# Transformer block: cross-attention, quantised feed-forward, top-two mixture of experts

A Trainium2 kernel in raw Bass, and a series of changes to it. Each change is traced through the code, then its result is given.

The kernel runs a pipelined attention and feed-forward part over the batch, sorting the token rows by expert into `xe_d` on the way, and then works through `TILES` tiles of 128 rows. For each tile the sync engine loads one of four `xt` slots, and the tensor engine transposes it. The scalar engine evacuates the transpose, the first product is passed through ReLU into `hbT`, and a second product follows. The vector engine copies the chosen expert's weights, adds `b2r` and extracts the row numbers into `row_out`, by which the gpsimd queue scatters `ye` to `ye_d`. Semaphores that count tiles (`xT_out`, `h_out`, `hbT_in`, `y_out`, `ye_in`, `out_id`, `ye_st0` to `ye_st3`) order the engines, and each slot index is the tile number modulo the slot count.

## The inputs

The reference program's inputs, by name, type and shape:

~~~text
x: float32 [32, 128, 128]
ctx_2048: float32 [32, 77, 256]
mask_BxS2_if0: int32 [32, 77]
g_xattn: float32 [2]
g_ffn: float32 [2]
L0_xattn_Wq: float32 [128, 1024]
L0_xattn_Wkv: float32 [256, 2048]
L0_xattn_null_kv: float32 [2, 64]
L0_xattn_Wout: float32 [1024, 128]
L0_xattn_ln_scale: float32 [128]
L0_xattn_ln_bias: float32 [128]
L0_ffn_w1: float32 [512, 128]
L0_ffn_conv_w: float32 [512, 1, 3]
L0_ffn_conv_b: float32 [512]
L0_ffn_w2: float32 [128, 512]
L1_xattn_W_in: float32 [128, 128]
L1_xattn_b_in: float32 [128]
L1_xattn_g_res: float32 [128]
L1_xattn_g_init: float32 [256]
L1_ffn_Wg: float32 [128, 8]
L1_ffn_W1: float32 [8, 128, 512]
L1_ffn_b1: float32 [8, 512]
L1_ffn_W2: float32 [8, 512, 128]
L1_ffn_b2: float32 [8, 128]
~~~

## The kernel

This version passes the check below. Parts that the changes do not touch are left out, as marked.

~~~python
from contextlib import ExitStack
import numpy as np
import concourse.bass as bass
from concourse import mybir
F32 = mybir.dt.float32
F32R = mybir.dt.float32r
BF16 = mybir.dt.bfloat16
I32 = mybir.dt.int32
U32 = mybir.dt.uint32
ALU = mybir.AluOpType
ACT = mybir.ActivationFunctionType
AX = mybir.AxisListType
MAGIC = 1.5 * 2.0**23
LN_EPS = 1e-5
XATTN_EPS = 1e-6
QUANT_FLOOR = 1e-5
PATCH_CLIP = 65536.0
def need(eng, sem, count):
    if isinstance(count, int) and count <= 0:
        return
    eng.wait_ge(sem, count)
def chain(eng, sem, count):
    done = [0]
    def link(ins, wait=need):
        done[0] += 1
        ins.then_inc(sem, 1)
        wait(eng, sem, count + done[0])
    return link
def build(nc, a, out):
    B, S, D = a["x"].shape
    J, C = a["ctx_2048"].shape[1:]
    INNER = a["L0_xattn_Wq"].shape[1]
    DH = a["L0_xattn_null_kv"].shape[1]
    H = INNER // DH
    F = a["L0_ffn_w1"].shape[0]
    E = a["L1_ffn_Wg"].shape[1]
    FF = a["L1_ffn_W1"].shape[2]
    assert S == 128 and D == 128 and C == 256 and DH == 64 and B % 4 == 0
    GB = 4
    NG = B // GB
    QH = H // 4
    JN = J + 1
    CC = C // 128
    FC = F // 128
    FFC = FF // 128
    SCALE = DH**-0.5
    CAP = B * S + 128
    TILES = 2 * B * S // 128 + E
    PADS = 2 * E
    DX = D + 1
    POWERS = 12
    CT_LAST = 4 * (NG - 2) + 3 + 8 + 1
# ... lines 53 to 57 left out
    with ctx:
        def sb(name, shape, dtype=F32):
            return ctx.enter_context(nc.sbuf_tensor(name, shape, dtype))
        def sem(name):
            return ctx.enter_context(nc.semaphore(name))
        x_res = sb("x_res", [128, B, D])
        G = sb("G", [128, 2, GB, H, JN])
# ... lines 65 to 108 left out
        V = sb("V", [JN, 2, H, DH + 1])
# ... lines 110 to 128 left out
        pick = sb("pick", [J, S])
        xs = sb("xs", [128, 2, 2, DX])
        result_row = sb("result_row", [128, B, 2])
        xsT = sb("xsT", [128, S])
# ... lines 133 to 153 left out
        row_f = sb("row_f", [128, 2])
        row_out = sb("row_out", [128, 4, 1], U32)
        pad_row = sb("pad_row", [1, E], I32)
        tile_no = sb("tile_no", [1, TILES])
        tile_at = sb("tile_at", [1, 2, TILES], I32)
        n_rows = sb("n_rows", [1, 4, E])
        best_all = sb("best_all", [128, B, 2])
# ... lines 161 to 163 left out
        def part(n):
            taken[0] += n
            assert taken[0] <= 2 * GB * H * JN
            return flat[:, taken[0] - n:taken[0]]
        wq = part(INNER)
        wk = part(CC * INNER).rearrange("p (c n) -> p c n", c=CC)
# ... lines 170 to 175 left out
        w2t = part(F // 2).bitcast(BF16)
        eW1 = flat[:, 0:E * (FF + FFC)].rearrange("p (e f) -> p e f", e=E)
        b2r = flat[:, E * (2 * FF + FFC):E * (2 * FF + FFC + D)].rearrange("p (e d) -> p e d", e=E)
        eW2 = flat[:, E * (FF + FFC):E * (2 * FF + FFC)].rearrange("p (e c d) -> p e c d", e=E, c=FFC)
        wv = ffn[:, :, :].rearrange("p (c a) n -> p c (a n)", c=CC)
        eq = attnT[:, :, :, :].rearrange("p a c s -> p (a c s)")[:, 0:16 * J].bitcast(BF16).rearrange(
            "p (t j) -> p t j", t=32)
        at_most = ffn[0:1, :, :].rearrange("p a n -> p (a n)")[:, 0:TILES * E].rearrange("p (t e) -> p t e", e=E)
        at_most_n = ffn[0:1, :, :].rearrange("p a n -> p (a n)")[:, TILES * E:2 * TILES * E].rearrange("p (t e) -> p t e", e=E)
        tile_f = ffn[0:1, :, :].rearrange("p a n -> p (a n)")[:, 2 * TILES * E:2 * TILES * E + 6 * TILES].rearrange("p (i t) -> p i t", i=6)
        len_i = sb("len_i", [128, J], I32)
        len_f = sb("len_f", [128, J])
        len_sum = sb("len_sum", [128, J])
        len_wrap = sb("len_wrap", [128, J])
        token_no = sb("token_no", [128, 32])
        edge = sb("edge", [128, 32])
        edges = sb("edges", [B, S])
        edge_sum = sb("edge_sum", [B, S])
        zero_row = sb("zero_row", [128, 128])
        plug = sb("plug", [B, S], BF16)
        with ExitStack() as first:
            def weights(name, shape):
                return first.enter_context(nc.sbuf_tensor(name, shape, F32R))
            A_hi = weights("A_hi", [128, CC, H, D])
            A_lo = weights("A_lo", [128, CC, H, D])
            wv_hi = weights("wv_hi", [128, CC, INNER])
        w1_now = sb("w1_now", [128, 4, FF + FFC])
        xt = sb("xt", [128, 4, DX])
        xtT = sb("xtT", [128, 2, 128])
        w2_now = sb("w2_now", [128, 2, FFC, D])
        hbT = sb("hbT", [128, 4, FFC, 128])
        ye = sb("ye", [128, 4, D])
        pads = sb("pads", [128, PADS, DX])
        yg = pads[:, :, :].rearrange("p t d -> p (t d)")[:, 0:4 * GB * D].rearrange("p (i b k d) -> p i b k d", i=2, b=GB, k=2)
        bank = [ctx.enter_context(nc.psum_tensor(f"bank{i}", [128, 512], F32)) for i in range(8)]
        SC, PT, AV, YH, GC, VO, T1, T2 = bank
        edge_d = nc.dram_tensor("edge_d", (B, S), F32, kind="Internal").ap()
        xe_d = nc.dram_tensor("xe_d", (E * CAP + 128 * E, DX), F32, kind="Internal").ap()
        ye_d = nc.dram_tensor("ye_d", (2 * B * S + 128 * PADS, D), F32, kind="Internal").ap()
        plug_d = nc.dram_tensor("plug_d", (B, S), BF16, kind="Internal").ap()
        ld_names = ["wq", "wk", "x0", "x1", "wv", "wout", "len", "small", "row", "edge", "plug_st", "plug", "moe"]
        ld = {n: sem(f"loaded_{n}") for n in ld_names}
        ld_rows = [sem(f"loaded_rows{i}") for i in range(2)]
# ... lines 219 to 230 left out
        gates_ready = sem("gates_ready")
        shift_ready = sem("shift_ready")
        main_ready = sem("main_ready")
        names = """s_done pT_done av_done oT_done G_done V_done xT_done conv_done qT_done w2_done hT_done
            T3_done L1_done T4_done gate_done dep_done cT_done y_done
            exp_ready oT_ready pT_ready G_ready xThi_ready T3_ready cThi_ready hT_ready tanh_ready qT_ready xsT_ready
            norm_ready sub_ready V_ready h1_ready h3_ready xTlo_ready cTlo_ready pick_ready conv_ready z_ready
            xq_ready x3_ready x4_ready xs_ready hp_ready dep_ready gate_taken y_taken x2_ready
            st1 st2 st3 st4 sty stc rs1 rs2 rs3 rs4 rsy rsc q_ready xb_ready cv_ready
            c_soft c_norm c_y c_st c_h2 c_conv c_gate c_pool1 c_pool2 c_pool3 c_pool4 c_pooly c_poolc
            g_exp stored c_moe moe_sum mask_ready pos_done pos_taken row_ready so_far_ready c_row
            scattered0 scattered1 n_done rows_known tiles_known padded xt_in0 xt_in1 xt_in2 xt_in3 xT_out xT_in
            h_out w1_in w2_in hbT_in y_out ye_in ye_st0 ye_st1 ye_st2 ye_st3 pads_ready id_ready out_id got0 got1""".split()
        m = {n: sem(n) for n in names}
        raw_sem = [sem(f"raw_{n}") for n in ("y", "x", "x2", "x3", "x4", "c")]
        def valid(b, n=B):
            return not isinstance(b, int) or 0 <= b < n
        def apart(eng, sem, count):
            if isinstance(count, int) and count <= 0:
                return
            if not isinstance(count, int):
                at = counts[eng.engine]
                eng.reg_mov(at, count)
                count = at
            eng.wait_ge(main_ready, 1)
            eng.wait_ge(sem, count)
        def pad_experts(eng, experts):
            eng.wait_ge(m["rows_known"], 1)
            for e in experts:
                at = eng.value_load(pad_row[0:1, e:e + 1], min_val=0, max_val=E * CAP - 128)
                eng.dma_start(xe_d[bass.ds(at, 128), :], pads[:, e, :]).then_inc(m["padded"], 16)
        def expert(eng, i, j):
            at = tile_at[0:1, 1, i:i + 1] if isinstance(i, int) else tile_at[0:1, 1, bass.ds(i, 1)]
            e = eng.value_load(at, min_val=0, max_val=E - 1)
            eng.reg_mov(experts[eng.engine][j % 4], e)
            return e
        def expert_before(eng, j, lag):
            return eng.snap(experts[eng.engine][(j - lag) % 4], min_val=0, max_val=E - 1)
        def G_banks(g):
            return (GC, SC, PT, AV) if isinstance(g, int) and g < 0 else (GC,)
        def upto(n, last):
            return min(n, last) if isinstance(n, int) else n
        def back(b, q, k, d):
            return b + (q - d) // 4, (q - d) % 4, (k + (q - d) // 4) % 4
        def program(eng, slot):
            def group(g):
                for j in range(16):
                    slot(g, j // 4, j % 4, 4 * g + j // 4, 16 * g + j)
            for g in (-2, -1, 0, 1):
                group(g)
            with eng.Fori(2, NG - 1) as g:
                group(g)
            for g in (NG - 1, NG):
                group(g)
        counts = {e.engine: e.alloc_register(f"count_{i}") for i, e in enumerate((nc.vector, nc.gpsimd))}
        experts = {e.engine: [e.alloc_register(f"expert_{i}_{j}") for j in range(4)]
                   for i, e in enumerate((nc.vector,))}
        block = ctx.enter_context(nc.Block())
        SMALL = 17
        LEN_LOADS = 4
        NULL_LOADS = 4
        @block.sync
        def _(sp):
            kv = a["L0_xattn_Wkv"].rearrange("(c p) n -> p c n", p=128)
            sp.dma_start(rows[:, 0, :], a["ctx_2048"][0]).then_inc(ld_rows[0], 16)
            sp.dma_start(wq, a["L0_xattn_Wq"]).then_inc(ld["wq"], 16)
            sp.dma_start(wk, kv[:, :, 0:INNER]).then_inc(ld["wk"], 16)
            sp.dma_start(wv, kv[:, :, INNER:2 * INNER]).then_inc(ld["wv"], 16)
            nk = a["L0_xattn_null_kv"]
# ... lines 300 to 332 left out
            def slot(g, k, q, b, s):
                if q == 0:
                    if not isinstance(b, int) or 0 <= b + 9 < CT_LAST:
                        need(sp, m["cT_done"], b + 8)
                        sp.dma_start(rows[:, (k + 1) % 2, :], a["ctx_2048"][(b + 9) % B]).then_inc(ld_rows[(k + 1) % 2], 16)
                    if valid(b - 1):
                        need(sp, m["hp_ready"], b - 2)
                        sp.dma_start(patch[:, (k + 1) % 2, :], a["ctx_2048"][b - 1]).then_inc(ld_patch[(k + 1) % 2], 16)
# ... lines 341 to 343 left out
            sp.wait_ge(m["s_done"], 4 * B)
            sp.dma_start(eW1[:, :, 0:FF], a["L1_ffn_W1"].rearrange("e p f -> p e f")).then_inc(ld["moe"], 16)
            sp.dma_start(eW2, a["L1_ffn_W2"].rearrange("e (c p) d -> p e c d", p=128)).then_inc(ld["moe"], 16)
            sp.dma_start(b2r, a["L1_ffn_b2"].partition_broadcast(128)).then_inc(ld["moe"], 16)
            for e in range(E):
                sp.dma_start(eW1[:, e, FF:FF + FFC], a["L1_ffn_b1"][e].rearrange("(c p) -> p c", p=128),
                             allow_slow_non_contiguous=True).then_inc(ld["moe"], 16)
            sp.wait_ge(m["pads_ready"], 2)
            sp.dma_start(xe_d[E * CAP:E * CAP + 128 * E, :].rearrange("(t p) d -> p t d", p=128), pads[:, E:PADS, :])\
                .then_inc(m["padded"], 16)
            pad_experts(sp, range(0, E // 2))
            for i in range(2):
                sp.wait_ge(m[f"scattered{i}"], 16 * B)
            sp.wait_ge(m["tiles_known"], 1)
            sp.wait_ge(m["padded"], 16 * (E + 1))
            def load_tile(u, j):
                at = sp.value_load(tile_at[0:1, 0, bass.ds(4 * u + j, 1)], min_val=0, max_val=E * CAP + 128 * (E - 1))
                need(sp, m["xT_out"], 4 * u - 3 + j)
                need(sp, m["out_id"], 4 * u - 3 + j)
                sp.dma_start(xt[:, j, :], xe_d[bass.ds(at, 128), :]).then_inc(m[f"xt_in{j}"], 16)
            for j in range(4):
                load_tile(0, j)
            with sp.Fori(1, TILES // 4) as u:
                for j in range(4):
                    load_tile(u, j)
            out_v = out.rearrange("(t b) s d -> t s b d", b=GB)
            with sp.Fori(0, NG) as t:
                sp.wait_ge(m["moe_sum"], 2 * GB * (t + 1))
                sp.dma_start(out_v[t], x_res[:, bass.ds(GB * t, GB), :]).then_inc(m["stored"], 16)
            sp.wait_ge(m["stored"], 16 * NG)
        @block.gpsimd
        def _(pool):
            pool.memset(nullk[:, :], 0.0).then_inc(prep_pool, 1)
            pool.memset(V[:, :, :, :], 1.0).then_inc(prep_pool, 1)
            pool.memset(ident[:, :], 0.0).then_inc(prep_pool, 1)
            pool.memset(ones[:, :], 1.0).then_inc(prep_pool, 1)
            pool.memset(half[:, :], -0.5).then_inc(prep_pool, 1)
# ... lines 381 to 407 left out
            step(pool.iota(result_row[:, :, :], pattern=[[2 * S, B], [1, 2]], base=0, channel_multiplier=2,
                           allow_small_or_imprecise_dtypes=True))
            step(pool.iota(tile_no[:, :], pattern=[[1, TILES]], base=0, channel_multiplier=0,
                           allow_small_or_imprecise_dtypes=True))
            def rstd(b, var, root, ready, sem_c, src, eps, stat):
                apart(pool, stat, b + 1)
                step = chain(pool, sem_c, b)
                step(pool.tensor_scalar(var[:, :], src, eps, None, ALU.add))
                pool.tensor_tensor(root[:, :], var[:, :], half[0:root.shape[0], :], ALU.pow).then_inc(ready, 1)
            def slot(g, k, q, b, s):
                if isinstance(b, int) and b == B + 1 and q == 0:
                    pool.wait_ge(m["V_done"], 4 * B)
                    pool.wait_ge(m["G_done"], 16 * NG)
                    pool.memset(pads[:, :, :], 0.0).then_inc(m["pads_ready"], 1)
                    pool.wait_ge(m["pads_ready"], 1)
                    pool.iota(pads[:, :, D], pattern=[[128, PADS]], base=2 * B * S, channel_multiplier=1,
                              allow_small_or_imprecise_dtypes=True).then_inc(m["pads_ready"], 1)
                if q == 0:
                    if valid(b - 2):
# ... lines 427 to 465 left out
                if q == 3 and valid(b - 4):
                    apart(pool, m["id_ready"], b - 3)
                    apart(pool, m["row_ready"], b - 3)
                    for i in range(2):
# ... lines 470 to 475 left out
            def put(u, j):
                i = 4 * u + j
                apart(pool, m["ye_in"], i + 1)
                apart(pool, m["out_id"], i + 1)
                pool.indirect_dma_start(ye_d, bass.IndirectOffsetOnAxis(ap=row_out[:, j, :], axis=0), ye[:, j, :], None)\
                    .then_inc(m[f"ye_st{j}"], 16)
            for j in range(4):
                put(0, j)
            with pool.Fori(1, TILES // 4) as u:
                for j in range(4):
                    put(u, j)
            for j in range(4):
                pool.wait_ge(m[f"ye_st{j}"], 16 * (TILES // 4))
        JOBS = 21
        A_JOBS = range(6, 14)
        TAP_JOBS = range(17, 20)
        def a_job(n):
            r = (n - 6) % 4
            return (n - 6) // 4, 8 * (r // 2) + r % 2
        def low_parts(n):
            return sum(j in A_JOBS or j in TAP_JOBS for j in range(n))
        @block.tensor
        def _(pe):
# ... lines 499 to 548 left out
            def split3(o, w_hi, w_lo, x_hi, x_lo, first, last):
                pe.matmul(o, w_lo, x_hi, start=first, stop=False)
                pe.matmul(o, w_hi, x_lo, start=False, stop=False)
                return pe.matmul(o, w_hi, x_hi, start=False, stop=last)
            def slot(g, k, q, b, s):
# ... lines 554 to 559 left out
                if valid(s - 2, 4 * B):
# ... lines 561 to 570 left out
                    mm.then_inc(m["av_done"], 1)
                if isinstance(s, int) and s == 0:
                    pe.wait_ge(m["G_ready"], 16)
                if valid(b):
# ... lines 575 to 638 left out
                if q == 1:
                    if valid(b - 4):
                        need(pe, m["xsT_ready"], b - 3)
                        pe.matmul(T2[:, 0:E], xsT[:, :], w_gate[:, :], start=True, stop=True).then_inc(m["gate_done"], 1)
                    if not isinstance(b, int) or 0 <= b + 8 < CT_LAST:
                        need(pe, ld_rows[k % 2], 16 * (2 * g + (k + 8) // 2 + 1))
                        need(pe, m["y_taken"], b - 1)
# ... lines 646 to 678 left out
                    t = s - 3
                    bt, qt, kt = back(b, q, k, 3)
                    need(pe, m["norm_ready"], t + 1)
                    need(pe, m["oT_ready"], t)
                    need(pe, m["V_ready"], upto(s + 5, 4 * B))
                    for i in range(2):
                        mm = pe.transpose(VO[:, 256 + 128 * i:384 + 128 * i], attn[:, qt % 2, 128 * i:128 * i + 128], ident[:, :])
                    mm.then_inc(m["oT_done"], 1)
            program(pe, slot)
            pe.wait_ge(m["so_far_ready"], B)
            pe.wait_ge(m["pos_taken"], B)
            pe.matmul(AV[:, 264:264 + E], ones_bf[:, :], so_far[:, :], start=True, stop=True).then_inc(m["n_done"], 1)
            pe.wait_ge(ld["moe"], 16 * (3 + E))
            pe.wait_ge(m["tiles_known"], 1)
            def transpose_rows(i, j):
                pe.wait_ge(m[f"xt_in{j % 4}"], 4 * (i - j % 4) + 16)
                need(pe, m["xT_in"], i - 1)
                pe.transpose(bank[j % 2][:, 0:128], xt[:, j % 4, 0:D], ident[:, :]).then_inc(m["xT_out"], 1)
            def tile(i, j, n=TILES):
                if valid(i, n):
                    pe.wait_ge(m["xT_in"], i + 1)
                    pe.wait_ge(m["w1_in"], i + 1)
                    need(pe, m["hbT_in"], i - 1)
                    for c in range(FFC):
                        mm = pe.matmul(bank[2 + j % 2][:, 128 * c:128 * c + 128], w1_now[:, j % 4, 128 * c:128 * c + 128],
                                       xtT[:, j % 2, :], start=True, stop=True)
                    mm.then_inc(m["h_out"], 1)
                if valid(i + 1, n):
                    transpose_rows(i + 1, j + 1)
                if valid(i - 2, n):
                    pe.wait_ge(m["hbT_in"], i - 1)
                    pe.wait_ge(m["w2_in"], i - 1)
                    need(pe, m["ye_in"], i - 3)
                    for c in range(FFC):
                        mm = pe.matmul(bank[6 + j % 2][:, 0:D], hbT[:, (j + 2) % 4, c, :], w2_now[:, j % 2, c, :], start=(c == 0), stop=(c == FFC - 1))
                    mm.then_inc(m["y_out"], 1)
            transpose_rows(0, 0)
            for j in range(4):
                tile(j, j)
            with pe.Fori(1, TILES // 4 - 1) as u:
                for j in range(4):
                    tile(4 * u + j, j)
            for j in range(6):
                tile(TILES - 4 + j, j)
        @block.scalar
        def _(act):
            for i in range(LEN_LOADS):
                act.dma_start(len_i[B * i:B * i + B, :], a["mask_BxS2_if0"]).then_inc(ld["len"], 16)
            act.dma_start(w1, a["L0_ffn_w1"].rearrange("(c p) d -> p c d", p=128)).then_inc(ld["small"], 16)
            act.dma_start(w2, a["L0_ffn_w2"]).then_inc(ld["small"], 16)
            for n in range(JOBS):
                b8 = bank[n % 8]
                act.wait_ge(prep_pe, n + 1)
                if n < 2:
                    ins = act.activation(wqT[:, 4 * n:4 * n + 4, :].rearrange("p h d -> p (h d)"), b8[:, :], ACT.Copy, scale=SCALE)
                elif n < 6:
                    ins = act.activation(wkT[:, 2 * (n - 2):2 * (n - 2) + 2, :].rearrange("p h c -> p (h c)"), b8[:, :], ACT.Copy)
                elif n < 14:
                    c, h0 = a_job(n)
                    ins = act.activation(A_hi[:, c, h0:h0 + 7:2, :], b8[:, :].rearrange("p (h d) -> p h d", h=4), ACT.Copy)
                elif n == 14:
                    ins = act.activation(gnull[:, :], b8[:, 0:H], ACT.Copy)
                elif n == 15:
                    ins = act.activation(wmean[:, :], b8[:, 0:2], ACT.Copy, scale=1.0 / (F * D))
                elif n == 16:
                    ins = act.activation(w_inT[:, :], b8[:, 0:128], ACT.Copy, scale=g_res[:, :])
                elif n < 20:
                    ins = act.activation(tap_hi[:, n - 17, :], b8[:, :], ACT.Copy)
                else:
                    ins = act.activation(w2q[:, :, :].rearrange("p c d -> p (c d)"), b8[:, 0:256].bitcast(BF16), ACT.Copy)
                ins.then_inc(prep_act, 1)
                if n == 13:
                    act.wait_ge(ld["wv"], 16)
# ... lines 752 to 755 left out
            def slot(g, k, q, b, s):
# ... lines 757 to 772 left out
                if q == 0 and valid(b - 3):
                    need(act, m["z_ready"], b - 2)
                    need(act, m["qT_done"], b - 3)
                    act.activation(q3[:, :], z3, ACT.Copy, bias=-MAGIC).then_inc(m["q_ready"], 1)
                if valid(b):
                    need(act, m["sub_ready"], s + 1)
# ... lines 779 to 802 left out
                if q == 0 and valid(b - 3):
                    need(act, m["qT_done"], b - 2)
                    need(act, m["w2_done"], b - 3)
                    act.activation(q3T[:, :, :].rearrange("p c s -> p (c s)"), T1[:, 0:256].bitcast(BF16), ACT.Copy)\
                        .then_inc(m["qT_ready"], 1)
                if q == 1 and (not isinstance(b, int) or 0 <= b + 8 < CT_LAST):
                    need(act, m["cT_done"], b + 9)
                    need(act, m["G_done"], 16 * (g + 1))
# ... lines 811 to 823 left out
            act.wait_ge(m["c_moe"], 1)
            act.activation(gp[:, 1, :], gp[:, 0, :], ACT.Exp).then_inc(m["g_exp"], 1)
            act.wait_ge(m["pads_ready"], 2)
            pad_experts(act, range(E // 2, E))
            def tile(i, j, n=TILES):
                if valid(i, n):
                    act.wait_ge(m["xT_out"], i + 1)
                    need(act, m["h_out"], i - 1)
                    act.activation(xtT[:, j % 2, :], bank[j % 2][:, 0:128], ACT.Copy).then_inc(m["xT_in"], 1)
                if valid(i - 1, n):
                    act.wait_ge(m["h_out"], i)
                    act.wait_ge(m["w1_in"], i)
                    need(act, m["y_out"], i - 4)
                    for c in range(FFC):
                        ins = act.activation(hbT[:, (j + 3) % 4, c, :], bank[2 + (j + 1) % 2][:, 128 * c:128 * c + 128], ACT.Relu,
                                             bias=w1_now[:, (j + 3) % 4, FF + c:FF + c + 1])
                    ins.then_inc(m["hbT_in"], 1)
            for j in range(8):
                tile(j, j)
            with act.Fori(2, TILES // 4) as u:
                for j in range(4):
                    tile(4 * u + j, j)
            tile(TILES, 0)
            for j in range(4):
                act.wait_ge(m[f"ye_st{j}"], 16 * (TILES // 4))
            y_v = ye_d[0:2 * B * S, :].rearrange("(t b p k) d -> t p b k d", b=GB, p=S, k=2)
            for i in range(2):
                act.dma_start(yg[:, i, :, :, :], y_v[i]).then_inc(m[f"got{i}"], 16)
            with act.Fori(1, NG // 2) as u:
                for i in range(2):
                    act.wait_ge(m["moe_sum"], 2 * GB * (2 * u + i - 1))
                    act.dma_start(yg[:, i, :, :, :], y_v[2 * u + i]).then_inc(m[f"got{i}"], 16)
        @block.vector
        def _(dve):
            step = chain(dve, prep_chain, 0)
# ... lines 859 to 871 left out
            for n in A_JOBS:
                c, h0 = a_job(n)
                dve.wait_ge(prep_act, n + 1)
                dve.tensor_tensor(A_lo[:, c, h0:h0 + 7:2, :], bank[n % 8][:, :].rearrange("p (h d) -> p h d", h=4),
                                  A_hi[:, c, h0:h0 + 7:2, :].bitcast(F32), ALU.subtract).then_inc(prep_dve, 1)
            dve.wait_ge(ld["row"], 16)
# ... lines 878 to 897 left out
            for n in TAP_JOBS:
                dve.wait_ge(prep_act, n + 1)
                dve.tensor_tensor(tap_lo[:, n - 17, :], bank[n % 8][:, :], tap_hi[:, n - 17, :].bitcast(F32), ALU.subtract)\
                    .then_inc(prep_dve, 1)
            dve.wait_ge(prep_act, JOBS)
            for i in range(2):
                ins = dve.tensor_copy(G[:, i, :, :, J], gnull[:, :].unsqueeze(1).broadcast_to([128, GB, H]))
            ins.then_inc(main_ready, 1)
            dve.wait_ge(ld["x0"], 16)
            dve.wait_ge(ld["x1"], 16)
            dve.wait_ge(ld["plug"], 16)
            dve.wait_ge(prep_pool, 17)
            def stats(b, src, raw, ready, written=None):
                if written:
                    apart(dve, written, b + 1)
                dve.bn_stats(raw[:, :], src).then_inc(ready, 1)
            def moments(b, raw, mv, ready, done):
                apart(dve, ready, b + 1)
                dve.bn_aggr(mv[:, :], raw[:, :]).then_inc(done, 1)
            def norm_by(dst, src, mv, root):
                return dve.tensor_scalar(dst, src, mv[:, 0:1], root[:, 0:1], ALU.subtract, ALU.mult)
            def slot(g, k, q, b, s):
                t = s - 2
# ... lines 921 to 947 left out
                if q == 0:
# ... lines 949 to 968 left out
                    if valid(b - 4):
                        dve.tensor_copy(xs[:, k % 2, :, D], result_row[:, b - 4, :]).then_inc(m["id_ready"], 1)
                    if valid(b - 2):
                        stats(b - 2, x_res[:, b - 2, :], raw2, raw_sem[2], m["x2_ready"])
                        moments(b - 2, raw2, mv2, raw_sem[2], m["st2"])
                if q == 1:
# ... lines 975 to 991 left out
                    if valid(b - 2):
# ... lines 993 to 998 left out
                        dve.tensor_scalar(xq[:, :], z2[:, :], -MAGIC, qs2[:, 1:2], ALU.add, ALU.mult).then_inc(m["xq_ready"], 1)
                    if not isinstance(b, int) or 0 <= b + 8 < CT_LAST:
                        need(dve, m["cThi_ready"], b + 9)
                        dve.tensor_tensor(ctxT_lo[:, g % 2, :, k * J:k * J + J], YH[:, 0:CC * J].rearrange("p (c j) -> p c j", c=CC),
# ... lines 1003 to 1085 left out
            n = [0]
            def row(ins):
                n[0] += 1
                ins.then_inc(m["c_moe"], 1)
                dve.wait_ge(m["c_moe"], n[0])
            row(dve.tensor_tensor(gp[:, 0, :], best_all[:, :, 1], best_all[:, :, 0], ALU.subtract))
# ... lines 1092 to 1101 left out
            dve.wait_ge(m["V_done"], 4 * B)
            no_of = tile_no[:, :].unsqueeze(2).broadcast_to([1, TILES, E])
            row(dve.tensor_tensor(at_most, n_rows[0:1, 3, :].unsqueeze(1).broadcast_to([1, TILES, E]), no_of, ALU.is_le))
            row(dve.tensor_reduce(tile_f[:, 0, :], at_most, AX.X, ALU.add))
            row(dve.tensor_tensor(at_most_n, at_most, n_rows[0:1, 2, :].unsqueeze(1).broadcast_to([1, TILES, E]), ALU.mult))
            row(dve.tensor_reduce(tile_f[:, 1, :], at_most_n, AX.X, ALU.add))
            row(dve.tensor_tensor(tile_f[:, 2, :], tile_no[:, :], tile_f[:, 1, :], ALU.subtract))
            row(dve.tensor_scalar(tile_f[:, 3, :], tile_f[:, 0, :], float(CAP), None, ALU.mult))
            row(dve.scalar_tensor_tensor(tile_f[:, 4, :], tile_f[:, 2, :], 128.0, tile_f[:, 3, :], ALU.mult, ALU.add))
            row(dve.tensor_copy(tile_at[:, 0, :], tile_f[:, 4, :]))
            dve.tensor_scalar(tile_at[:, 1, :], tile_f[:, 0, :], float(E - 1), None, ALU.min).then_inc(m["tiles_known"], 1)
            dve.wait_ge(m["tiles_known"], 1)
            dve.wait_ge(m["g_exp"], 1)
            row(dve.tensor_scalar(gp[:, 2, :], gp[:, 1, :], 1.0, None, ALU.add))
            row(dve.reciprocal(gp[:, 3, :], gp[:, 2, :]))
            row(dve.tensor_scalar(gp[:, 3, :], gp[:, 3, :], gates[:, 3:4], None, ALU.mult))
            row(dve.tensor_tensor(gp[:, 4, :], gp[:, 1, :], gp[:, 3, :], ALU.mult))
            dve.wait_ge(ld["moe"], 16 * (3 + E))
            def take_weight(i, j):
                e = expert(dve, i, j)
                need(dve, m["h_out"], i - 3)
                need(dve, m["hbT_in"], i - 3)
                dve.tensor_copy(w1_now[:, j % 4, :], eW1[:, e, :]).then_inc(m["w1_in"], 1)
            def tile(i, j, n=TILES):
                if valid(i + 1, n):
                    take_weight(i + 1, j + 1)
                if valid(i - 1, n):
                    e = expert_before(dve, j, 1)
                    need(dve, m["y_out"], i - 2)
                    dve.tensor_copy(w2_now[:, (j + 1) % 2, :, :], eW2[:, e, :, :]).then_inc(m["w2_in"], 1)
                if valid(i - 2, n):
                    e = expert_before(dve, j, 2)
                    dve.wait_ge(m["y_out"], i - 1)
                    if not isinstance(i, int) or i >= 6:
                        dve.wait_ge(m[f"ye_st{(j + 2) % 4}"], 4 * (i - 2 - (j + 2) % 4) if isinstance(i, int) else 4 * (i - j) + (-16 + 16 * (j // 2)))
                    dve.tensor_tensor(ye[:, (j + 2) % 4, :], bank[6 + j % 2][:, 0:D], b2r[:, e, :], ALU.add).then_inc(m["ye_in"], 1)
                if valid(i - 1, n):
                    dve.wait_ge(m["xT_out"], i)
                    if not isinstance(i, int) or i >= 5:
                        dve.wait_ge(m[f"ye_st{(j + 3) % 4}"], 4 * (i - 1 - (j + 3) % 4) if isinstance(i, int) else 4 * (i - j) - (16 if j == 0 else 0))
                    dve.tensor_copy(row_out[:, (j + 3) % 4, :], xt[:, (j + 3) % 4, D:DX]).then_inc(m["out_id"], 1)
            take_weight(0, 0)
            for j in range(8):
                tile(j, j)
            with dve.Fori(2, TILES // 4 - 1) as u:
                for j in range(4):
                    tile(4 * u + j, j)
            for j in range(6):
                tile(TILES - 4 + j, j)
            def add(u, i):
                t = 2 * u + i
                dve.wait_ge(m[f"got{i}"], 16 * (u + 1))
                for kk in range(2):
                    for jb in range(GB):
                        x_at = x_res[:, GB * t + jb, :]
                        dve.scalar_tensor_tensor(x_at, yg[:, i, jb, kk, :], gp[:, 3 + kk, bass.ds(GB * t + jb, 1)],
                                                 x_at, ALU.mult, ALU.add).then_inc(m["moe_sum"], 1)
                    dve.wait_ge(m["moe_sum"], 2 * GB * t + GB * (kk + 1))
            with dve.Fori(0, NG // 2) as u:
                for i in range(2):
                    add(u, i)
_INS = ["x", "ctx_2048", "mask_BxS2_if0", "g_xattn", "g_ffn", "L0_xattn_Wq", "L0_xattn_Wkv", "L0_xattn_null_kv",
# ... lines 1164 to 1166 left out
def kernel(**inputs):
    import concourse.bacc as bacc
    from concourse.bass_utils import run_bass_kernel_spmd
    nc = bacc.Bacc("TRN2", target_bir_lowering=False, num_devices=1)
    arrays, handles = {}, {}
    for name in _INS:
        arr = np.ascontiguousarray(inputs[name])
        arrays[name] = arr
        handles[name] = nc.dram_tensor(name, arr.shape, mybir.dt.from_np(arr.dtype), kind="ExternalInput").ap()
    out = nc.dram_tensor("out", arrays["x"].shape, F32, kind="ExternalOutput").ap()
    build(nc, handles, out)
    r = run_bass_kernel_spmd(nc, [arrays], core_ids=[0])
    return r.results[0]["out"]
~~~

## The check

Each version is built for the chip and then run in the instruction-level simulator with its race detector on. The run must end, and the outputs must be finite and agree with the reference within bounds. A version can fail by a data race (a PSUM bank conflict among them), a semaphore race, a deadlock, NaN or inf, wrong values, a read of memory that it has not written, or a refusal by the build. The simulator fills memory that was never written with NaN and refuses most reads of bytes that still belong to an earlier tile.

## Change 1, to the kernel above

~~~diff
--- before.py
+++ after.py
@@ -199,11 +199,10 @@
             A_hi = weights("A_hi", [128, CC, H, D])
             A_lo = weights("A_lo", [128, CC, H, D])
             wv_hi = weights("wv_hi", [128, CC, INNER])
-        w1_now = sb("w1_now", [128, 4, FF + FFC])
+        w1_now = sb("w1_now", [128, 2, FF + FFC])
         xt = sb("xt", [128, 4, DX])
         xtT = sb("xtT", [128, 2, 128])
-        w2_now = sb("w2_now", [128, 2, FFC, D])
-        hbT = sb("hbT", [128, 4, FFC, 128])
+        hbT = sb("hbT", [128, 2, FFC, 128])
         ye = sb("ye", [128, 4, D])
         pads = sb("pads", [128, PADS, DX])
         yg = pads[:, :, :].rearrange("p t d -> p (t d)")[:, 0:4 * GB * D].rearrange("p (i b k d) -> p i b k d", i=2, b=GB, k=2)
@@ -240,7 +239,7 @@
             c_soft c_norm c_y c_st c_h2 c_conv c_gate c_pool1 c_pool2 c_pool3 c_pool4 c_pooly c_poolc
             g_exp stored c_moe moe_sum mask_ready pos_done pos_taken row_ready so_far_ready c_row
             scattered0 scattered1 n_done rows_known tiles_known padded xt_in0 xt_in1 xt_in2 xt_in3 xT_out xT_in
-            h_out w1_in w2_in hbT_in y_out ye_in ye_st0 ye_st1 ye_st2 ye_st3 pads_ready id_ready out_id got0 got1""".split()
+            h_out w1_in hbT_in y_out ye_in ye_st0 ye_st1 ye_st2 ye_st3 pads_ready id_ready out_id got0 got1""".split()
         m = {n: sem(n) for n in names}
         raw_sem = [sem(f"raw_{n}") for n in ("y", "x", "x2", "x3", "x4", "c")]
         def valid(b, n=B):
@@ -264,8 +263,8 @@
             e = eng.value_load(at, min_val=0, max_val=E - 1)
             eng.reg_mov(experts[eng.engine][j % 4], e)
             return e
-        def expert_before(eng, j, lag):
-            return eng.snap(experts[eng.engine][(j - lag) % 4], min_val=0, max_val=E - 1)
+        def expert_before(eng, j):
+            return eng.snap(experts[eng.engine][(j - 2) % 4], min_val=0, max_val=E - 1)
         def G_banks(g):
             return (GC, SC, PT, AV) if isinstance(g, int) and g < 0 else (GC,)
         def upto(n, last):
@@ -284,7 +283,7 @@
                 group(g)
         counts = {e.engine: e.alloc_register(f"count_{i}") for i, e in enumerate((nc.vector, nc.gpsimd))}
         experts = {e.engine: [e.alloc_register(f"expert_{i}_{j}") for j in range(4)]
-                   for i, e in enumerate((nc.vector,))}
+                   for i, e in enumerate((nc.vector, nc.tensor))}
         block = ctx.enter_context(nc.Block())
         SMALL = 17
         LEN_LOADS = 4
@@ -700,17 +699,18 @@
                     pe.wait_ge(m["w1_in"], i + 1)
                     need(pe, m["hbT_in"], i - 1)
                     for c in range(FFC):
-                        mm = pe.matmul(bank[2 + j % 2][:, 128 * c:128 * c + 128], w1_now[:, j % 4, 128 * c:128 * c + 128],
+                        mm = pe.matmul(bank[2 + j % 2][:, 128 * c:128 * c + 128], w1_now[:, j % 2, 128 * c:128 * c + 128],
                                        xtT[:, j % 2, :], start=True, stop=True)
                     mm.then_inc(m["h_out"], 1)
+                    expert(pe, i, j)
                 if valid(i + 1, n):
                     transpose_rows(i + 1, j + 1)
                 if valid(i - 2, n):
+                    w = eW2[:, expert_before(pe, j), :, :]
                     pe.wait_ge(m["hbT_in"], i - 1)
-                    pe.wait_ge(m["w2_in"], i - 1)
                     need(pe, m["ye_in"], i - 3)
                     for c in range(FFC):
-                        mm = pe.matmul(bank[6 + j % 2][:, 0:D], hbT[:, (j + 2) % 4, c, :], w2_now[:, j % 2, c, :], start=(c == 0), stop=(c == FFC - 1))
+                        mm = pe.matmul(bank[6 + j % 2][:, 0:D], hbT[:, j % 2, c, :], w[:, c, :], start=(c == 0), stop=(c == FFC - 1))
                     mm.then_inc(m["y_out"], 1)
             transpose_rows(0, 0)
             for j in range(4):
@@ -833,17 +833,18 @@
                 if valid(i - 1, n):
                     act.wait_ge(m["h_out"], i)
                     act.wait_ge(m["w1_in"], i)
-                    need(act, m["y_out"], i - 4)
+                    need(act, m["y_out"], i - 2)
                     for c in range(FFC):
-                        ins = act.activation(hbT[:, (j + 3) % 4, c, :], bank[2 + (j + 1) % 2][:, 128 * c:128 * c + 128], ACT.Relu,
-                                             bias=w1_now[:, (j + 3) % 4, FF + c:FF + c + 1])
+                        ins = act.activation(hbT[:, (j + 1) % 2, c, :], bank[2 + (j + 1) % 2][:, 128 * c:128 * c + 128], ACT.Relu,
+                                             bias=w1_now[:, (j + 1) % 2, FF + c:FF + c + 1])
                     ins.then_inc(m["hbT_in"], 1)
-            for j in range(8):
+            for j in range(4):
                 tile(j, j)
-            with act.Fori(2, TILES // 4) as u:
+            with act.Fori(1, TILES // 4) as u:
                 for j in range(4):
                     tile(4 * u + j, j)
-            tile(TILES, 0)
+            for j in range(2):
+                tile(TILES + j, j)
             for j in range(4):
                 act.wait_ge(m[f"ye_st{j}"], 16 * (TILES // 4))
             y_v = ye_d[0:2 * B * S, :].rearrange("(t b p k) d -> t p b k d", b=GB, p=S, k=2)
@@ -1119,18 +1120,14 @@
             dve.wait_ge(ld["moe"], 16 * (3 + E))
             def take_weight(i, j):
                 e = expert(dve, i, j)
-                need(dve, m["h_out"], i - 3)
-                need(dve, m["hbT_in"], i - 3)
-                dve.tensor_copy(w1_now[:, j % 4, :], eW1[:, e, :]).then_inc(m["w1_in"], 1)
+                need(dve, m["h_out"], i - 1)
+                need(dve, m["hbT_in"], i - 1)
+                dve.tensor_copy(w1_now[:, j % 2, :], eW1[:, e, :]).then_inc(m["w1_in"], 1)
             def tile(i, j, n=TILES):
                 if valid(i + 1, n):
                     take_weight(i + 1, j + 1)
-                if valid(i - 1, n):
-                    e = expert_before(dve, j, 1)
-                    need(dve, m["y_out"], i - 2)
-                    dve.tensor_copy(w2_now[:, (j + 1) % 2, :, :], eW2[:, e, :, :]).then_inc(m["w2_in"], 1)
                 if valid(i - 2, n):
-                    e = expert_before(dve, j, 2)
+                    e = expert_before(dve, j)
                     dve.wait_ge(m["y_out"], i - 1)
                     if not isinstance(i, int) or i >= 6:
                         dve.wait_ge(m[f"ye_st{(j + 2) % 4}"], 4 * (i - 2 - (j + 2) % 4) if isinstance(i, int) else 4 * (i - j) + (-16 + 16 * (j // 2)))
~~~

The change removes `w2_now` and `w2_in`, has the tensor engine read `eW2` through its own expert registers, and halves `w1_now` and `hbT` to two slots. Two things are to be checked: whether each `w1_now` and `hbT` slot is rewritten only after its last reader has finished, and whether `expert_before` on the tensor engine yields the expert of tile `i - 2`.

Tile `i` writes `w1_now[:, j % 2, :]`, last used by tile `i - 2`. In `take_weight`, the waits for `h_out` and `hbT_in` at `i - 1` cover tiles 0 to `i - 2`, so that tile's matmuls and its bias-reading activation have finished. The scalar engine's step `i` writes tile `i - 1` into the `hbT` slot of tile `i - 3`, and `need(act, m["y_out"], i - 2)` covers tiles 0 to `i - 3`. `y_out` is raised by a tile's last matmul, and the Trainium skill's page "TensorE: Matmul & The Clock Gate" states that matmuls finish in program order. Both buffers hold.

On the tensor engine `expert(pe, i, j)` sets register `j % 4`, and `expert_before` reads `(j - 2) % 4`. In between, only `(j - 1) % 4` and `j % 4` are written. At `j = 0` register 2 comes from the previous trip; the closing `j = 4` and `j = 5` read 2 and 3. `eW2` is covered by `pe.wait_ge(ld["moe"], 16 * (3 + E))`, so each second product uses the expert of tile `i - 2`.

Verdict: it passes the check.

Result: the version passed the check.

## Change 2, on top of change 1

~~~diff
--- before.py
+++ after.py
@@ -357,13 +357,13 @@
             sp.wait_ge(m["padded"], 16 * (E + 1))
             def load_tile(u, j):
                 at = sp.value_load(tile_at[0:1, 0, bass.ds(4 * u + j, 1)], min_val=0, max_val=E * CAP + 128 * (E - 1))
-                need(sp, m["xT_out"], 4 * u - 3 + j)
-                need(sp, m["out_id"], 4 * u - 3 + j)
                 sp.dma_start(xt[:, j, :], xe_d[bass.ds(at, 128), :]).then_inc(m[f"xt_in{j}"], 16)
             for j in range(4):
                 load_tile(0, j)
             with sp.Fori(1, TILES // 4) as u:
                 for j in range(4):
+                    sp.wait_ge(m["xT_out"], 4 * u - 3 + j)
+                    sp.wait_ge(m["out_id"], 4 * u - 3 + j)
                     load_tile(u, j)
             out_v = out.rearrange("(t b) s d -> t s b d", b=GB)
             with sp.Fori(0, NG) as t:
@@ -702,7 +702,6 @@
                         mm = pe.matmul(bank[2 + j % 2][:, 128 * c:128 * c + 128], w1_now[:, j % 2, 128 * c:128 * c + 128],
                                        xtT[:, j % 2, :], start=True, stop=True)
                     mm.then_inc(m["h_out"], 1)
-                    expert(pe, i, j)
                 if valid(i + 1, n):
                     transpose_rows(i + 1, j + 1)
                 if valid(i - 2, n):
@@ -712,6 +711,8 @@
                     for c in range(FFC):
                         mm = pe.matmul(bank[6 + j % 2][:, 0:D], hbT[:, j % 2, c, :], w[:, c, :], start=(c == 0), stop=(c == FFC - 1))
                     mm.then_inc(m["y_out"], 1)
+                if valid(i, n):
+                    expert(pe, i, j)
             transpose_rows(0, 0)
             for j in range(4):
                 tile(j, j)
@@ -833,7 +834,7 @@
                 if valid(i - 1, n):
                     act.wait_ge(m["h_out"], i)
                     act.wait_ge(m["w1_in"], i)
-                    need(act, m["y_out"], i - 2)
+                    need(act, m["y_out"], i - 3)
                     for c in range(FFC):
                         ins = act.activation(hbT[:, (j + 1) % 2, c, :], bank[2 + (j + 1) % 2][:, 128 * c:128 * c + 128], ACT.Relu,
                                              bias=w1_now[:, (j + 1) % 2, FF + c:FF + c + 1])
@@ -843,8 +844,7 @@
             with act.Fori(1, TILES // 4) as u:
                 for j in range(4):
                     tile(4 * u + j, j)
-            for j in range(2):
-                tile(TILES + j, j)
+            tile(TILES, 0)
             for j in range(4):
                 act.wait_ge(m[f"ye_st{j}"], 16 * (TILES // 4))
             y_v = ye_d[0:2 * B * S, :].rearrange("(t b p k) d -> t p b k d", b=GB, p=S, k=2)
@@ -1124,6 +1124,10 @@
                 need(dve, m["hbT_in"], i - 1)
                 dve.tensor_copy(w1_now[:, j % 2, :], eW1[:, e, :]).then_inc(m["w1_in"], 1)
             def tile(i, j, n=TILES):
+                if valid(i, n):
+                    dve.wait_ge(m["xT_out"], i + 1)
+                    need(dve, m[f"ye_st{j % 4}"], 4 * (i - j % 4))
+                    dve.tensor_copy(row_out[:, j % 4, :], xt[:, j % 4, D:DX]).then_inc(m["out_id"], 1)
                 if valid(i + 1, n):
                     take_weight(i + 1, j + 1)
                 if valid(i - 2, n):
@@ -1132,11 +1136,6 @@
                     if not isinstance(i, int) or i >= 6:
                         dve.wait_ge(m[f"ye_st{(j + 2) % 4}"], 4 * (i - 2 - (j + 2) % 4) if isinstance(i, int) else 4 * (i - j) + (-16 + 16 * (j // 2)))
                     dve.tensor_tensor(ye[:, (j + 2) % 4, :], bank[6 + j % 2][:, 0:D], b2r[:, e, :], ALU.add).then_inc(m["ye_in"], 1)
-                if valid(i - 1, n):
-                    dve.wait_ge(m["xT_out"], i)
-                    if not isinstance(i, int) or i >= 5:
-                        dve.wait_ge(m[f"ye_st{(j + 3) % 4}"], 4 * (i - 1 - (j + 3) % 4) if isinstance(i, int) else 4 * (i - j) - (16 if j == 0 else 0))
-                    dve.tensor_copy(row_out[:, (j + 3) % 4, :], xt[:, (j + 3) % 4, D:DX]).then_inc(m["out_id"], 1)
             take_weight(0, 0)
             for j in range(8):
                 tile(j, j)
~~~

The change moves `load_tile`'s waits into the loop, the tensor engine's `expert` call later and the `row_out` copy earlier, drops the scalar engine's last `tile` call, and lowers its `y_out` wait to `i - 3`. Two things are to be checked: whether the `row_out` copy waits for the scatter that last used its slot, and whether each `hbT` slot's matmuls finish before its rewrite.

The copy at the head of `tile` writes `row_out[:, j % 4, :]`, last scattered for tile `i - 4`. Each `put` adds 16 to its slot's semaphore, so that scatter completes the count `4 * (i - j % 4)`, which `need(dve, m[f"ye_st{j % 4}"], 4 * (i - j % 4))` asks for. The first four tiles ask for 0. `row_out` is protected.

`hbT` has two slots. The scalar engine's step `i` writes tile `i - 1` into the slot of tile `i - 3`, whose second matmuls bring `y_out` to `i - 2`. `need(act, m["y_out"], i - 3)` stops one tile short, and at `i = 3` it asks for 0 and returns at once.

The tensor engine's step 2 issues tile 2's first matmuls, raising `h_out` to 3, then tile 3's transpose, raising `xT_out` to 4, then the second matmuls that read tile 0 from slot 0. Step 3's other waits, on `xT_out`, `h_out` and `w1_in`, are all met before that read ends. The activation can overwrite slot 0 while it is being read.

Verdict: it fails with a data race.

Result: the version failed with a data race.

~~~text
RaceCondition: Single-core race (core 0)
WRITE(hbT) without proper synchronization with prior op READ(hbT) which is PE instruction #4236, but this WRITE is only synchronized with PE instructions through #4235.
Prior Instruction I-5946 :  PE Matmult out=[dt.float32@bank6_set:[[512, 128], [1, 128]]] in=[dt.float32@G_set:R[PE_tmp_5944][[9984, 128], [1, 128]], dt.float32@hbT_set:[[1024, 128], [1, 128]]] start_tensor_calc=True stop_tensor_calc=False tile_size=(128, 128) tile_position=(0, 0) 
Current Instruction I-8289 : ACT Activation wait:S[w1_in]>=3 out=[dt.float32@hbT_set:[[1024, 128], [1, 128]]] in=[dt.float32@bank2_set:[[512, 128], [1, 128]], dt.float32@w1_now_set+512:[[1032, 128], [1, 1]], 1, 0] func=ActivationFunctionType.Relu 
~~~

## Change 3, on top of change 1

~~~diff
--- before.py
+++ after.py
@@ -357,13 +357,13 @@
             sp.wait_ge(m["padded"], 16 * (E + 1))
             def load_tile(u, j):
                 at = sp.value_load(tile_at[0:1, 0, bass.ds(4 * u + j, 1)], min_val=0, max_val=E * CAP + 128 * (E - 1))
-                need(sp, m["xT_out"], 4 * u - 3 + j)
-                need(sp, m["out_id"], 4 * u - 3 + j)
                 sp.dma_start(xt[:, j, :], xe_d[bass.ds(at, 128), :]).then_inc(m[f"xt_in{j}"], 16)
             for j in range(4):
                 load_tile(0, j)
             with sp.Fori(1, TILES // 4) as u:
                 for j in range(4):
+                    sp.wait_ge(m["xT_out"], 4 * u - 3 + j)
+                    sp.wait_ge(m["out_id"], 4 * u - 3 + j)
                     load_tile(u, j)
             out_v = out.rearrange("(t b) s d -> t s b d", b=GB)
             with sp.Fori(0, NG) as t:
@@ -702,7 +702,6 @@
                         mm = pe.matmul(bank[2 + j % 2][:, 128 * c:128 * c + 128], w1_now[:, j % 2, 128 * c:128 * c + 128],
                                        xtT[:, j % 2, :], start=True, stop=True)
                     mm.then_inc(m["h_out"], 1)
-                    expert(pe, i, j)
                 if valid(i + 1, n):
                     transpose_rows(i + 1, j + 1)
                 if valid(i - 2, n):
@@ -712,6 +711,8 @@
                     for c in range(FFC):
                         mm = pe.matmul(bank[6 + j % 2][:, 0:D], hbT[:, j % 2, c, :], w[:, c, :], start=(c == 0), stop=(c == FFC - 1))
                     mm.then_inc(m["y_out"], 1)
+                if valid(i, n):
+                    expert(pe, i, j)
             transpose_rows(0, 0)
             for j in range(4):
                 tile(j, j)
@@ -833,7 +834,7 @@
                 if valid(i - 1, n):
                     act.wait_ge(m["h_out"], i)
                     act.wait_ge(m["w1_in"], i)
-                    need(act, m["y_out"], i - 2)
+                    need(act, m["y_out"], i - 3)
                     for c in range(FFC):
                         ins = act.activation(hbT[:, (j + 1) % 2, c, :], bank[2 + (j + 1) % 2][:, 128 * c:128 * c + 128], ACT.Relu,
                                              bias=w1_now[:, (j + 1) % 2, FF + c:FF + c + 1])
@@ -843,8 +844,7 @@
             with act.Fori(1, TILES // 4) as u:
                 for j in range(4):
                     tile(4 * u + j, j)
-            for j in range(2):
-                tile(TILES + j, j)
+            tile(TILES, 0)
             for j in range(4):
                 act.wait_ge(m[f"ye_st{j}"], 16 * (TILES // 4))
             y_v = ye_d[0:2 * B * S, :].rearrange("(t b p k) d -> t p b k d", b=GB, p=S, k=2)
@@ -1124,6 +1124,10 @@
                 need(dve, m["hbT_in"], i - 1)
                 dve.tensor_copy(w1_now[:, j % 2, :], eW1[:, e, :]).then_inc(m["w1_in"], 1)
             def tile(i, j, n=TILES):
+                if valid(i, n):
+                    dve.wait_ge(m["xT_out"], i + 1)
+                    need(dve, m[f"ye_st{j % 4}"], 4 * (i - j % 4))
+                    dve.tensor_copy(row_out[:, j % 4, :], xt[:, j % 4, D:DX]).then_inc(m["out_id"], 1)
                 if valid(i + 1, n):
                     take_weight(i + 1, j + 1)
                 if valid(i - 2, n):
~~~

The change adds a `row_out` copy at the head of the vector engine's `tile`, keeping the later one, relocates `load_tile`'s waits and the tensor engine's `expert` call, and lowers the scalar engine's `y_out` wait to `i - 3`. Two things are to be checked: whether `out_id` still counts one finished copy per tile for its waiters, and whether each `hbT` slot is read before its rewrite.

Two copies per tile now raise `out_id`: the head copy in step `i` and the kept one in step `i + 1`. On the vector queue, tile 0's head copy makes it 1, tile 1's makes it 2, and only then does tile 0's kept copy make it 3. The sync engine refills `xt` slot 0 with tile 4 after `sp.wait_ge(m["out_id"], 4 * u - 3 + j)`, which is 1 at `u = 1`, `j = 0`. The head copy meets it. The kept copy has yet to read slot 0, and `dve.wait_ge(m["xT_out"], i)` does not hold off the refill, so it can put tile 4's row numbers into tile 0's `row_out`.

`hbT` is open as well: step `i` rewrites the slot of tile `i - 3`, while `need(act, m["y_out"], i - 3)` covers tiles only to `i - 4`. That first matters at step 3, behind tile 2's first matmuls, which need the weights taken in vector step 1. Tile 0's kept copy stands directly behind that weight copy with its wait met, so the unordered read of `xt` comes first.

Verdict: it fails with a data race.

Result: the version failed with a data race.

~~~text
RaceCondition: Single-core race (core 0)
READ(xt) without proper synchronization with prior op WRITE(xt) that updates xt_in0 to 32, but this READ only waited on xt_in0 >= 16. The prior op is SDMA packets on HWDGE queue of SP (qSPDynamicHW) engines 0,1,2,3,4,5,6,7,8,9,10,11,12,13,14,15 (#115 on engine 0).
Prior Instruction I-383 :  SP DMACopy out=[dt.float32@xt_set:[[516, 128], [1, 129]], R64[SP_bcreg0_lo:SP_bcreg0_hi]] in=[dt.float32@xe_d_set:R[SP_tmp_381][[129, 128], [1, 129]], R64[SP_bcreg0_lo:SP_bcreg0_hi]] queue=qSPDynamicHW mode=Copy oob_is_err=True cce_op=AluOpType.bypass single_packet=False ant_dge_precooked=True  update:S[xt_in0]+=16
Current Instruction I-11519 : DVE TensorCopy wait:S[xT_out]>=1 out=[dt.uint32@row_out_set:[[4, 128], [1, 1]]] in=[dt.float32@xt_set+128:[[516, 128], [1, 1]]]  update:S[out_id]++1
~~~

## Change 4, on top of change 1

~~~diff
--- before.py
+++ after.py
@@ -357,13 +357,13 @@
             sp.wait_ge(m["padded"], 16 * (E + 1))
             def load_tile(u, j):
                 at = sp.value_load(tile_at[0:1, 0, bass.ds(4 * u + j, 1)], min_val=0, max_val=E * CAP + 128 * (E - 1))
-                need(sp, m["xT_out"], 4 * u - 3 + j)
-                need(sp, m["out_id"], 4 * u - 3 + j)
                 sp.dma_start(xt[:, j, :], xe_d[bass.ds(at, 128), :]).then_inc(m[f"xt_in{j}"], 16)
             for j in range(4):
                 load_tile(0, j)
             with sp.Fori(1, TILES // 4) as u:
                 for j in range(4):
+                    sp.wait_ge(m["xT_out"], 4 * u - 3 + j)
+                    sp.wait_ge(m["out_id"], 4 * u - 3 + j)
                     load_tile(u, j)
             out_v = out.rearrange("(t b) s d -> t s b d", b=GB)
             with sp.Fori(0, NG) as t:
@@ -702,7 +702,6 @@
                         mm = pe.matmul(bank[2 + j % 2][:, 128 * c:128 * c + 128], w1_now[:, j % 2, 128 * c:128 * c + 128],
                                        xtT[:, j % 2, :], start=True, stop=True)
                     mm.then_inc(m["h_out"], 1)
-                    expert(pe, i, j)
                 if valid(i + 1, n):
                     transpose_rows(i + 1, j + 1)
                 if valid(i - 2, n):
@@ -712,6 +711,8 @@
                     for c in range(FFC):
                         mm = pe.matmul(bank[6 + j % 2][:, 0:D], hbT[:, j % 2, c, :], w[:, c, :], start=(c == 0), stop=(c == FFC - 1))
                     mm.then_inc(m["y_out"], 1)
+                if valid(i, n):
+                    expert(pe, i, j)
             transpose_rows(0, 0)
             for j in range(4):
                 tile(j, j)
@@ -843,8 +844,7 @@
             with act.Fori(1, TILES // 4) as u:
                 for j in range(4):
                     tile(4 * u + j, j)
-            for j in range(2):
-                tile(TILES + j, j)
+            tile(TILES, 0)
             for j in range(4):
                 act.wait_ge(m[f"ye_st{j}"], 16 * (TILES // 4))
             y_v = ye_d[0:2 * B * S, :].rearrange("(t b p k) d -> t p b k d", b=GB, p=S, k=2)
@@ -1124,6 +1124,10 @@
                 need(dve, m["hbT_in"], i - 1)
                 dve.tensor_copy(w1_now[:, j % 2, :], eW1[:, e, :]).then_inc(m["w1_in"], 1)
             def tile(i, j, n=TILES):
+                if valid(i, n):
+                    dve.wait_ge(m["xT_out"], i + 1)
+                    need(dve, m[f"ye_st{j % 4}"], 4 * (i - j % 4))
+                    dve.tensor_copy(row_out[:, j % 4, :], xt[:, j % 4, D:DX]).then_inc(m["out_id"], 1)
                 if valid(i + 1, n):
                     take_weight(i + 1, j + 1)
                 if valid(i - 2, n):
@@ -1132,11 +1136,6 @@
                     if not isinstance(i, int) or i >= 6:
                         dve.wait_ge(m[f"ye_st{(j + 2) % 4}"], 4 * (i - 2 - (j + 2) % 4) if isinstance(i, int) else 4 * (i - j) + (-16 + 16 * (j // 2)))
                     dve.tensor_tensor(ye[:, (j + 2) % 4, :], bank[6 + j % 2][:, 0:D], b2r[:, e, :], ALU.add).then_inc(m["ye_in"], 1)
-                if valid(i - 1, n):
-                    dve.wait_ge(m["xT_out"], i)
-                    if not isinstance(i, int) or i >= 5:
-                        dve.wait_ge(m[f"ye_st{(j + 3) % 4}"], 4 * (i - 1 - (j + 3) % 4) if isinstance(i, int) else 4 * (i - j) - (16 if j == 0 else 0))
-                    dve.tensor_copy(row_out[:, (j + 3) % 4, :], xt[:, (j + 3) % 4, D:DX]).then_inc(m["out_id"], 1)
             take_weight(0, 0)
             for j in range(8):
                 tile(j, j)
~~~

The change moves the `row_out` copy to the head of the vector engine's `tile`, `load_tile`'s waits into the loop and the tensor engine's `expert` call after the second matmuls, and drops the scalar engine's last `tile` call. Two things are to be checked: whether the earlier copy's `xT_out` and `ye_st` waits protect `row_out` without a cycle, and whether `expert_before` still finds tile `i - 2`'s expert.

The head copy reads `xt` after `dve.wait_ge(m["xT_out"], i + 1)`, and tile `i`'s transpose had waited for the load. The refill by tile `i + 4` waits for `out_id` at `i + 1`, this copy's own count. Its `row_out` slot was last scattered for tile `i - 4`, which completes the count `4 * (i - j % 4)` asked of `ye_st`.

The transpose of tile `i` is in tensor step `i - 1`, which needs weights from vector step `i - 2` and a load released by the copy in step `i - 4`. The scatter of tile `i - 4` needs `ye_in` from vector step `i - 2`. Everything awaited is earlier, so there is no cycle. `load_tile(0, j)` had counts of at most 0, and `tile(TILES + 1, 1)` passed neither `valid` test.

`expert_before` reads register `(j - 2) % 4`, set at the end of step `i - 2`. Step `i - 1` sets `(j - 1) % 4`, and step `i` sets `j % 4` after its second matmuls. At `j = 0` register 2 survives from the previous trip; the closing `j = 4` and `j = 5` read 2 and 3, which hold the right experts.

Verdict: it passes the check.

Result: the version passed the check.

## Change 5, on top of change 1

~~~diff
--- before.py
+++ after.py
@@ -357,8 +357,6 @@
             sp.wait_ge(m["padded"], 16 * (E + 1))
             def load_tile(u, j):
                 at = sp.value_load(tile_at[0:1, 0, bass.ds(4 * u + j, 1)], min_val=0, max_val=E * CAP + 128 * (E - 1))
-                need(sp, m["xT_out"], 4 * u - 3 + j)
-                need(sp, m["out_id"], 4 * u - 3 + j)
                 sp.dma_start(xt[:, j, :], xe_d[bass.ds(at, 128), :]).then_inc(m[f"xt_in{j}"], 16)
             for j in range(4):
                 load_tile(0, j)
@@ -843,8 +841,7 @@
             with act.Fori(1, TILES // 4) as u:
                 for j in range(4):
                     tile(4 * u + j, j)
-            for j in range(2):
-                tile(TILES + j, j)
+            tile(TILES, 0)
             for j in range(4):
                 act.wait_ge(m[f"ye_st{j}"], 16 * (TILES // 4))
             y_v = ye_d[0:2 * B * S, :].rearrange("(t b p k) d -> t p b k d", b=GB, p=S, k=2)
~~~

The change deletes the `xT_out` and `out_id` waits from `load_tile` on the sync engine and replaces the scalar engine's two closing `tile` calls with `tile(TILES, 0)`. Two things are to be checked: whether each `xt` slot is refilled only after its transpose and its `row_out` copy have read it, and whether the dropped `tile(TILES + 1, 1)` call had no work to issue.

`xt` has four slots, so tile `4u + j` overwrites tile `4u - 4 + j`. Each slot has two readers: `transpose_rows`, which raises `xT_out`, and the vector engine's copy of column `D` into `row_out`, which raises `out_id`. The two deleted `need` lines were the sync loop's only waits on either. What is left in `load_tile` is a `value_load` from `tile_at`, ready since `tiles_known`, and the `dma_start`.

At `u = 1`, `j = 0` tile 4 is sent to slot 0 straight behind the four opening loads, whether or not tile 0 has been transposed. The Trainium skill's page "DMA: Bandwidth & Descriptors" says that DMA engines do not wait on semaphores; a wait belongs to the issuing sequencer, and here it has none. The `row_out` copy is exposed too, but it waits for the transpose's `xT_out`, so the transpose is the first read to be exposed.

The dropped `tile(TILES + 1, 1)` had no work: `valid(i, n)` and `valid(i - 1, n)` are both false. The missing waits alone let a load overwrite rows that the tensor engine is still reading.

Verdict: it fails with a data race.

Result: the version failed with a data race.

~~~text
RaceCondition: Single-core race (core 0)
WRITE(xt) without proper synchronization with prior op READ(xt) which is PE instruction #4220, but this WRITE is only synchronized with PE instructions through #4219. The current op is SDMA packets on HWDGE queue of SP (qSPDynamicHW) engines 0,1,2,3,4,5,6,7,8,9,10,11,12,13,14,15 (#115 on engine 0).
Prior Instruction I-5873 :  PE Matmult wait:S[xt_in0]>=16 out=[dt.float32@bank0_set:[[512, 128], [1, 128]]] in=[dt.float32@ident_set:[[128, 128], [1, 128]], dt.float32@xt_set:[[516, 128], [1, 128]]] start_tensor_calc=True stop_tensor_calc=True is_transpose=True tile_size=(128, 128) tile_position=(0, 0)  update:S[xT_out]++1
[cut]
~~~
